# DFT patch tokens, multi-head attention and gated expert feed-forward for eight samples

A Trainium2 kernel in raw Bass, and a series of changes to it. Each change is traced through the code, then its result is given.

Phase one runs one attention slot of 99 units per sample, and `side_steps` interleaves the other work with it: tokenising a coming pair, projections, values and finishing the previous sample. Every engine walks the same unit list, so each sees the steps in the same order, and outside the prologue and the epilogue numbered steps `g + i` share one PSUM bank through `side_full` and `side_free`. Row maxima for the softmax are computed ahead in three rotating PSUM banks, placed by `MAX_ORDER` and counted by `max_scores` and `max_done`. Each chunk's negated maxima are split into three bf16 parts and fed back by a `shift` step. Phase two runs the gated experts and stores the output, with every cross-engine order made by explicit semaphore waits.

## The inputs

The reference program's inputs, by name, type and shape:

~~~text
x: float32 [8, 64, 128, 64]
txt: float32 [8, 32, 64]
L0_tok_W: float32 [64, 1152]
L0_attn_w_qkv: float32 [192, 64]
L0_attn_w_proj: float32 [64, 64]
L0_attn_b_proj: float32 [64]
L0_ffn_gate_w: float32 [64, 8]
L0_ffn_gate_b: float32 [8]
L0_ffn_W1: float32 [8, 64, 128]
L0_ffn_b1: float32 [8, 128]
L0_ffn_W2: float32 [8, 128, 64]
L0_ffn_b2: float32 [8, 64]
~~~

## The kernel

This version passes the check below. Parts that the changes do not touch are left out, as marked.

~~~python
from contextlib import ExitStack
import concourse.bass as bass
from concourse import mybir
F32 = mybir.dt.float32
BF16 = mybir.dt.bfloat16
I32 = mybir.dt.int32
ALU = mybir.AluOpType
ACT = mybir.ActivationFunctionType
AX = mybir.AxisListType
P = 128
B, C, T, V = 8, 64, 128, 64
TXT = 32
D = 64
PATCH, STRIDE = 16, 8
NPATCH = T // STRIDE
NFREQ = PATCH // 2 + 1
IMG = V * NPATCH
L = IMG + TXT
H, DH = 4, 16
E, HID = 8, 128
PAIRS = B // 2
CH = L // 3
NCH = 3
QTP = IMG // P + 1
LP = QTP * P
KT = IMG // P
HALF = IMG // 2
SCALE = float(DH) ** -0.5
EPS = 1e-5
ROWS = 6 * DH
QC = [slice(0, 3 * P), slice(3 * P, 6 * P), slice(6 * P, L)]
QW = [q.stop - q.start for q in QC]
WQ = max(QW)
UPC = 1 + KT * H
UNITS = NCH * UPC
GROUPS = NCH * KT
TPC = 3
QR = H * TPC
Q_TILES = [TPC, TPC, TPC - 1]
MAX_OF = [2 * H * n + 1 for n in Q_TILES]
MAX_OF[-1] += NCH
MAXU = sum(MAX_OF) + NCH
PARTS = [(0, 0), (0, 1), (1, 0), (0, 2), (1, 1), (2, 0)]
C_ID, C_CENTRE, C_MEAN, C_FOLD, C_ORDER, C_TAIL, C_DFT = 0, 128, 256, 384, 448, 456, 488
TOK_ROWS = 2 * NFREQ
TOK_DIMS = P // TOK_ROWS
TOK_TILES = -(-D // TOK_DIMS)
C_COLS = C_DFT + 2 * 8 * TOK_DIMS
AT_VALUES = [0, 3]
AT_RECIP = 8
AT_NORMALISE = [24, 26, 28]
AT_FINISH = [27, 30, 33]
AT_SPREAD = [0, 2, 2]
AT_STACK = [1, 3]
AT_EMBED = [[34, 34, 38, 38, 42, 42, 46, 46], [50, 50, 54, 54, 58, 58, 62, 62]]
AT_VARY = [74, 75, 76]
AT_ROOT = [77, 78, 79, 80]
AT_TOKENISE = [AT_EMBED[0][-1], AT_EMBED[1][-1], 66, 68, 70, 72, AT_VARY[-1], 86, 88, 90]
AT_PROJECT = {"odd": [36, 39, 42], "even": [92, 94, 97]}
AT_FIRST = {"project": [0, 2, 4], "values": [8, 11]}
X_CUTS = 4
X_DMAS = 4 * (X_CUTS + 1) + 1
X_EARLY = 14
AT_LOAD = {"first": [2 + 3 * k for k in range(X_DMAS - X_EARLY)], "load": [30 + 3 * k for k in range(X_DMAS)]}
AT_FFN = 60
SHIFT_AFTER = 3
def max_order():
    order = [(0, 0, i) for i in range(SHIFT_AFTER)] + [(-1, NCH - 1, None)] + [(0, 0, i) for i in range(SHIFT_AFTER, MAX_OF[0])]
    for c in range(1, NCH):
        order += [(0, c, i) for i in range(SHIFT_AFTER)] + [(0, c - 1, None)] + [(0, c, i) for i in range(SHIFT_AFTER, MAX_OF[c])]
    return order
MAX_ORDER = max_order()
SHIFT_INDEX = {c: n + (MAXU if d < 0 else 0) for n, (d, c, i) in enumerate(MAX_ORDER) if i is None}
STARTS = [UPC * QW[0] * c for c in range(NCH)] + [UPC * L]
MAX_START = -41 * WQ
def unit_at(time):
    slot, time = divmod(time, STARTS[-1])
    c = max(c for c in range(NCH) if STARTS[c] <= time)
    return UNITS * slot + UPC * c + (time - STARTS[c]) // QW[c]
MAX_PLACE = [unit_at(MAX_START + STARTS[-1] * n // MAXU) for n in range(MAXU)]
LAST_SHIFT = MAX_PLACE[-1] + 1
def hosted(u, this, following):
    found = []
    for d in (0, 1):
        if not (this, following)[d]:
            continue
        for n, (back, c, i) in enumerate(MAX_ORDER):
            if MAX_PLACE[n] + UNITS * d == u and d + back >= 0:
                found.append((d + back, c, i, n - MAXU * back))
    if this and not following and u == LAST_SHIFT:
        found.append((0, NCH - 1, None, SHIFT_INDEX[NCH - 1]))
    return found
PV_LAG = 2 * H
N_SETUP = 13
SHIFT_DMAS = TPC
N_FFN = 8
PRESETS = 23
USES = {"tokenise": 10, "project": 3, "values": 2, "finish": 3}
def build(nc, x, txt, tok_w, w_qkv, w_proj, b_proj, gate_w, gate_b, w1, b1, w2, b2, consts, out):
    with ExitStack() as ctx:
        def sb(name, shape, dt=F32):
            return ctx.enter_context(nc.sbuf_tensor(name, shape, dt))
        def sem(name):
            return ctx.enter_context(nc.semaphore(name))
        recip_rows = nc.dram_tensor("recip_rows", [H, L], F32, kind="Internal").ap()
        cw_dram = nc.dram_tensor("gates_by_expert", [E, B * L], F32, kind="Internal").ap()
# ... lines 107 to 137 left out
        TILES = 2 * KT + 2
# ... lines 139 to 148 left out
        psum = ctx.enter_context(nc.psum_tensor("bank", [P, 8, 512], F32))
# ... lines 150 to 160 left out
        x_half = [sem("x_half0"), sem("x_half1")]
        side_full = sem("side_full")
        side_free = sem("side_free")
        roots_step = sem("roots_step")
        roots2_step = sem("roots2_step")
        h_copied = sem("h_copied")
        h_stored = sem("h_stored")
        part1_done = sem("part1_done")
        part2_done = sem("part2_done")
        part3_done = sem("part3_done")
        stacked = sem("stacked")
        v_ready = sem("v_ready")
        max_scores = sem("max_scores")
        max_done = sem("max_done")
        neg_max = sem("neg_max")
        neg_found = sem("neg_found")
        neg_step = sem("neg_step")
        shifted = sem("shifted")
        scores_ready = sem("scores_ready")
        exp_done = sem("exp_done")
        pv_done = sem("pv_done")
        o_ready = sem("o_ready")
        o_free = sem("o_free")
        den_moved = sem("den_moved")
        recip_done = sem("recip_done")
        recip_moved = sem("recip_moved")
        recip_spread = sem("recip_spread")
        on_ready = sem("on_ready")
        norm_full = sem("norm_full")
        norm_read = sem("norm_read")
        gate_step = sem("gate_step")
# ... lines 192 to 208 left out
        def sb1(name, shape, dt=F32):
            return phase1.enter_context(nc.sbuf_tensor(name, shape, dt))
        def sbe(name, shape, dt=F32):
            return early.enter_context(nc.sbuf_tensor(name, shape, dt, side="right"))
        qk_part = [sbe(f"part{i}", [P, L], BF16) for i in range(3)]
        xt = [sbe(f"x{i}", [P, NPATCH + 1, 4, V]) for i in range(2)]
        text_in = sbe("text_in", [TXT, 2, D])
# ... lines 216 to 232 left out
        N_HID, N_PROD, FOLDS, STORES, LAG = 4, 2, 3, 5, 2
        cwb = [ctx.enter_context(nc.sbuf_tensor(f"cwb{i}", [P, E, L], F32, side="right")) for i in range(2)]
# ... lines 235 to 238 left out
        out_tail = [sb(f"out_tail{i}", [TXT, 2, D]) for i in range(2)]
        g_values0 = USES["tokenise"] + USES["project"]
        g_slot0 = g_values0 + USES["values"]
        g_slot1 = g_slot0 + USES["values"] + 2 * USES["project"] + USES["tokenise"]
        per_slot = USES["values"] + USES["finish"] + USES["project"]
        per_round = 2 * per_slot + USES["tokenise"]
        g_epilogue = g_slot1 + 2 * per_round + 2 * per_slot - USES["project"] + USES["finish"]
        def slot_plan(odd, q):
            return (2 * q + 1, g_slot1 + per_round * q) if odd else (2 * q + 2, g_slot1 + per_slot + per_round * q)
        def side_steps(u, stages, b, par, q, g):
            ahead = q + 1 if par else q + 2
            order = []
            for i in range(3):
                if "finish" in stages and u == AT_SPREAD[i]:
                    order.append(("spread", i, b - 1, 1 - par, q, g))
            for i in range(2):
                if "following" in stages and u == AT_STACK[i] + (AT_FIRST["project"][-1] if "first" in stages else 0):
                    order.append(("stack", i, b + 1, 1 - par, q + 1, g))
            if u == AT_RECIP and "finish" in stages:
                order.append(("recip", 0, b - 1, 1 - par, q, g))
            if "load" in stages and u in AT_LOAD["load"]:
                order.append(("load", AT_LOAD["load"].index(u), None, None, q + 2, g))
            if "first" in stages and u in AT_LOAD["first"]:
                order.append(("load", X_EARLY + AT_LOAD["first"].index(u), None, None, 1, g))
            if "first" in stages and u == AT_FFN:
                order.append(("ffn", 0, None, None, None, g))
            for name, stage, at, t, tpar, pair in (
                    ("first", "project", AT_FIRST["project"], b + 1, 1 - par, q + 1),
                    ("first", "values", AT_FIRST["values"], b + 1, 1 - par, q + 1),
                    ("values", "values", AT_VALUES, b + 1, 1 - par, q + 1),
                    ("finish", "finish", AT_FINISH, b - 1, 1 - par, q),
                    ("tokenise", "tokenise", AT_TOKENISE, None, None, q + 2),
                    ("project", "project", AT_PROJECT["odd" if par else "even"], b + 2, par, ahead)):
                if name in stages:
                    if stage == "finish" and u in AT_NORMALISE:
                        order.append(("normalise", AT_NORMALISE.index(u), t, tpar, pair, g))
                    if stage == "tokenise":
                        for i in range(2):
                            for part, at_part in enumerate(AT_EMBED[i][:-1]):
                                if u == at_part:
                                    order.append(("embed", (i, part), None, None, pair, g))
                    if stage == "tokenise" and u in AT_VARY[:-1]:
                        order.append(("vary", AT_VARY.index(u), None, None, pair, g))
                    if u in at:
                        order.append((stage, at.index(u), t, tpar, pair, g))
                    if stage == "tokenise":
                        if u in AT_ROOT:
                            order.append(("root", 1 + AT_ROOT.index(u), None, None, pair, g))
                    g = g + USES[stage]
            return order
        def max_steps(u, stages, b, par):
            return [("maxima" if i is not None else "shift", (c, i, n), b + d, par ^ d, None, None)
                    for d, c, i, n in hosted(u, True, "following" in stages)]
        NORM = [("centre", 0), ("centre", 1), ("centre", 2), ("roots", 0), ("newton", 0), ("newton", 1), ("newton", 2),
                ("parts", 0), ("scale", 0), ("scale", 1), ("scale", 2), ("gates", 0)] \
            + [("choose", i) for i in range(6)] + [("turn", 0)]
        FIRST_NORM = dict(zip([50, 51, 52, 54, 55, 56, 57, 58, 60, 62, 64, 66, 68, 70, 72, 74, 76, 78, 81],
                              [[step] for step in NORM]))
        NEXT = ("following", "values")
        BESIDE = {0: ("following", "first", "tokenise", "project"), "odd": NEXT + ("load", "project", "finish"),
                  "even": NEXT + ("project", "finish", "tokenise"), 5: NEXT + ("project", "finish"),
                  6: NEXT + ("finish",), 7: ("finish",)}
        def run_phase1(eng, attend_unit, side, after_slot, norm_step=None, weigh_unit=None):
            def slot(b, par, q, g, stages):
                for u in range(UNITS):
                    attend_unit(b, par, u, g)
                    for step in max_steps(u, stages, b, par):
                        side(*step)
                    if weigh_unit:
                        weigh_unit(b, par, u, g)
                    for step in side_steps(u, stages, b, par, q, g):
                        side(*step)
                    if isinstance(b, int) and b == B - 1 and norm_step:
                        for name, i in FIRST_NORM.get(u, []):
                            norm_step(eng, name, i, 0)
                after_slot(b, par)
            for i in range(USES["tokenise"]):
                for j in range(7 if i < 2 else 0):
                    side("embed", (i, j), None, None, 0, 0)
                for j in range(2 if i == 6 else 0):
                    side("vary", j, None, None, 0, 0)
                side("tokenise", i, None, None, 0, 0)
                for j in range(4 if i == 6 else 0):
                    side("root", 1 + j, None, None, 0, 0)
            for i in range(USES["project"]):
                side("project", i, 0, 0, 0, USES["tokenise"])
            for i in range(2):
                side("stack", i, 0, 0, 0, 0)
            for i in range(USES["values"]):
                side("values", i, 0, 0, 0, g_values0)
            for u in range(MAX_PLACE[0], 0):
                for _, c, i, n in hosted(u, True, False):
                    side("maxima" if i is not None else "shift", (c, i, n), 0, 0, None, None)
            slot(0, 0, -1, g_slot0, BESIDE[0])
            for q in range(2):
# ... lines 334 to 343 left out
        def at_least(eng, s, value):
            if not isinstance(value, int) or value > 0:
                eng.wait_ge(s, value)
        def in_prologue(g):
            return isinstance(g, int) and g < g_values0
        def in_epilogue(g):
            return isinstance(g, int) and g == g_epilogue
        def step_bank(i, g):
            return banks[(g + i) % 8] if in_prologue(g) else banks[6] if in_epilogue(g) else side_bank
        def all_free(i, g):
            return in_prologue(g) and g + i in (1, 2, 4, 5, 8, 9, 11, 12)
        def full(eng, i, g):
            eng.wait_ge(side_full, g + i + 1)
            return step_bank(i, g)
        def freed(eng, i, g):
            at_least(eng, side_free, g + i + 1)
        def max_slot(t, c, i, n):
            if isinstance(t, int) and t == B - 1 and (c, i) == (NCH - 1, None):
                return MAXU * B - 1, 0, MAXU * B - 1
            t, n = (t + 1, n - MAXU) if n >= MAXU else (t, n)
            at = MAXU * t + n - 1
            if isinstance(t, int) and t == 0:
                at = n if n < SHIFT_AFTER else n - 1
                return at, n % 3, at - 1 if n in (SHIFT_AFTER + 1, SHIFT_AFTER + 2) else at - 2
            return at, n % 3, at if n == 0 else at - 2
        ROOT_STEPS = 16
        chunk = [slice(c * CH, (c + 1) * CH) for c in range(NCH)]
        NORM_TILES = [slice(P * t, min(P * t + P, L)) for t in range(KT + 1)]
        WIDE = 3 * P
        wide = [slice(WIDE * i, min(WIDE * i + WIDE, L)) for i in range(NCH)]
        def token_variances(bank, squares, part):
            for t in range(3 * part, 3 * part + 3):
                tokens = NORM_TILES[t]
                rows = slice(0, tokens.stop - tokens.start)
                last = nc.tensor.matmul(bank[rows, 2 * t:2 * t + 2], squares[:, tokens], mean[:, 0:P:D],
                                        start=True, stop=True)
            return last
        def first_guess(dve, bank, done, n):
            v, t = root_work[:, 0, :], root_work[:, 1, :]
            base = ROOT_STEPS * n
            full, tail = slice(0, 2 * KT), slice(2 * KT, 2 * KT + 2)
            nc.vector.tensor_scalar(v[:, full], bank[:, full], EPS, None, ALU.add).then_inc(done, 1)
            nc.vector.tensor_scalar(v[0:TXT, tail], bank[0:TXT, tail], EPS, None, ALU.add).then_inc(done, 1)
            dve.wait_ge(done, base + 2)
            nc.vector.tensor_scalar(t.bitcast(I32), v.bitcast(I32), 1, None, ALU.arith_shift_right).then_inc(done, 1)
            dve.wait_ge(done, base + 3)
            nc.vector.tensor_scalar(roots.bitcast(I32)[:, :], t.bitcast(I32), -1, 0x5F3759DF, ALU.mult, ALU.add)\
              .then_inc(done, 1)
        def newton_step(dve, k, done, n):
            v, t, y = root_work[:, 0, :], root_work[:, 1, :], roots[:, :]
            step = ROOT_STEPS * n + 4 + 3 * k
            dve.wait_ge(done, step)
            nc.vector.tensor_tensor(t, y, y, ALU.mult).then_inc(done, 1)
            dve.wait_ge(done, step + 1)
            nc.vector.scalar_tensor_tensor(out=t, in0=v, scalar=-0.5, in1=t, op0=ALU.mult, op1=ALU.mult)\
              .then_inc(done, 1)
            dve.wait_ge(done, step + 2)
            nc.vector.scalar_tensor_tensor(out=y, in0=t, scalar=1.5, in1=y, op0=ALU.add, op1=ALU.mult)\
              .then_inc(done, 1)
        def split_roots(dve, done, n):
            t, y = root_work[:, 1, :], roots[:, :]
            step = ROOT_STEPS * n + 13
            dve.wait_ge(done, step)
            nc.vector.tensor_copy(root_part[:, 0, :], y).then_inc(done, 1)
            dve.wait_ge(done, step + 1)
            nc.vector.tensor_tensor(t, y, root_part[:, 0, :], ALU.subtract).then_inc(done, 1)
            dve.wait_ge(done, step + 2)
            nc.vector.tensor_copy(root_part[:, 1, :], t).then_inc(done, 1)
            dve.wait_ge(done, step + 3)
            return nc.vector.tensor_tensor(root_part[:, 2, :], t, root_part[:, 1, :], ALU.subtract)
        def spread_roots(bank, i):
            for t in range(3 * i, 3 * i + 3):
                tokens = NORM_TILES[t]
                n = tokens.stop - tokens.start
                for part in range(3):
                    for bp in range(2):
                        col = 2 * t + bp
                        last = nc.tensor.matmul(bank[D * bp:D * bp + D, tokens.start - WIDE * i:tokens.stop - WIDE * i],
                                                root_part[0:n, part, col:col + 1].broadcast_to([n, D]),
                                                ident_half[0:n, 0:n], start=(part == 0), stop=(part == 2),
                                                skip_group_check=True)
            return last
        PER_PAIR = NCH * E
        NORM_FILLS = 2 * NCH + 3
        ROOTS, GATES, TURN = NCH, 2 * NCH + 1, 2 * NCH + 2
        CHOICE = 17
        order = cst[:, C_ORDER:C_ORDER + E]
        def norm_bank(p, fill):
            return banks[4 + fill % 3] if isinstance(p, int) and p == 0 else banks[7]
        def over_slots(ap):
            return ap.unsqueeze(1).broadcast_to([P, TILES, E])
        def over_experts(ap):
            return ap.broadcast_to([P, TILES, E])
        def norm_scalar(act, name, i, p):
            if name == "centre":
                act.wait_ge(norm_full, NORM_FILLS * p + i + 1)
                src = norm_bank(p, i)[:, 0:CH]
                nc.scalar.activation(xc[:, chunk[i]], src, ACT.Copy)
                nc.scalar.activation(sq[:, chunk[i]], src, ACT.Square).then_inc(norm_read, 1)
            elif (name, i) == ("choose", 1):
                act.wait_ge(gate_step, CHOICE * p + 2)
                nc.scalar.activation(gate_e[:, :, :], gate_e[:, :, :], ACT.Exp).then_inc(gate_exp, 1)
        v = nc.vector
        lg = logits[:, :, :]
        CHOOSE = [
# ... lines 449 to 516 left out
        def norm_tensor(pe, name, i, p):
# ... lines 518 to 523 left out
            if name == "centre":
                if i == 0:
                    if p == 0:
                        pe.wait_ge(max_done, MAXU * B)
                    elif p == 1:
                        pe.wait_ge(side_free, g_epilogue)
# ... lines 530 to 552 left out
        def store_gates(sp, p):
            sp.wait_ge(norm_read, NORM_FILLS * (p + 1))
            for bp in range(2):
                first = L * (2 * p + bp)
                sp.dma_start(cw_dram[:, first:first + IMG].rearrange("e (t j) -> t e j", t=KT),
                             cw_t[D * bp:D * bp + D, :]).then_inc(cw_stored, 16)
            sp.dma_start(cw_dram.rearrange("e (b l) -> b e l", b=B)[2 * p:2 * p + 2, :, IMG:L], cw_tail[:, :])\
              .then_inc(cw_stored, 16)
            sp.wait_ge(cw_stored, 16 * 3 * (p + 1))
        def load_x(eng, pair, k):
            if k < 4 * X_CUTS:
                (bp, th), cut = divmod(k // X_CUTS, 2), k % X_CUTS
# ... lines 565 to 577 left out
        def load_first_x(eng):
            for half, (first, n) in enumerate(((0, NPATCH // 2 + 1), (NPATCH // 2 + 1, NPATCH // 2 - 1))):
                for bp in range(2):
                    for th in range(2):
                        eng.dma_start(xt[bp][C * th:C * th + C, first:first + n, :, :],
                                      x[bp].rearrange("c (j h t) v -> h c j t v", h=2, t=4)[th, :, first:first + n])\
                           .then_inc(x_half[half], 16)
            for bp in range(2):
                for th in range(2):
                    eng.dma_start(xt[bp][C * th:C * th + C, NPATCH, :, :],
                                  x[bp][:, T - 1:T, :].broadcast_to([C, 4, V])).then_inc(x_half[1], 16)
            eng.dma_start(text_in[:, :, :], txt[0:2].rearrange("b t d -> t b d")).then_inc(x_half[1], 16)
        def load_ffn(eng):
            for half in range(2):
                rows = slice(D * half, D * half + D)
                eng.dma_start(proj_bias[rows, :], b_proj.rearrange("(n o) -> n o", o=1)).then_inc(ffn_loaded, 16)
                eng.dma_start(gate_sb[rows, :], gate_w).then_inc(ffn_loaded, 16)
                eng.dma_start(w1_sb[rows, :, :], w1.rearrange("e c n -> c e n")).then_inc(ffn_loaded, 16)
            eng.dma_start(gate_bias[:, :], gate_b.rearrange("(o e) -> o e", o=1).broadcast_to([P, E]))\
               .then_inc(ffn_loaded, 16)
            eng.dma_start(w2_sb[:, :, :], w2.rearrange("e n c -> n e c")).then_inc(ffn_loaded, 16)
        AT_NORM = {}
        for m, step in zip([0, 1, 2, 3, 4, 4, 5, 5, 6, 7, 8, 9, 10, 11, 12, 13, 14, 15, 16], NORM):
            AT_NORM.setdefault(m, []).append(step)
        AT_FOLD = [4, 9, 12]
        AT_CLOSE = {3: ("recip", 0), 6: ("normalise", 0), 7: ("normalise", 1), 8: ("normalise", 2),
# ... lines 604 to 619 left out
        with nc.Block() as block:
            @block.sync
            def _(sp):
                load_first_x(sp)
                def stack_parts(t, par, products):
                    for n in products:
                        a, k = PARTS[n]
                        rows = slice(n, ROWS, len(PARTS))
                        sp.dma_start(qs[par][rows, :, 0:L], qk_part[a][0:D, :]).then_inc(stacked, 16)
                        if t > 0:
                            sp.dma_start(ks[par][rows, :, 0:L], qk_part[k][D:P, :]).then_inc(stacked, 16)
                def attend_unit(b, par, u, g):
                    pass
                def side(stage, i, t, par, pair, g):
                    if (stage, i) == ("spread", 0):
                        sp.wait_ge(o_free, NCH * (t + 1))
# ... lines 636 to 657 left out
                    elif stage == "shift":
                        c = i[0]
                        at, _, _ = max_slot(t, *i)
                        sp.wait_ge(max_done, at + 1)
                        for j in range(TPC):
                            first = WQ * c + P * j
# ... lines 664 to 674 left out
                    elif stage == "finish" and i == 2 and par == 1:
# ... lines 676 to 678 left out
                        if not (isinstance(t, int) and t == B - 1):
                            sp.wait_ge(h_stored, 16 * (pair + 1))
                            sp.dma_start(h_res[:, :], h_new[:, :]).then_inc(h_copied, 16)
                run_phase1(nc.sync, attend_unit, side, lambda b, par: None,
                           lambda eng, name, i, p: store_gates(sp, p) if name == "turn" else None)
                def load_gates(p, chunks=range(NCH)):
                    at_least(sp, y_read, PER_PAIR * (p - 1))
                    for c in chunks:
                        for bp in range(2):
                            src = cw_dram.rearrange("e (b l) -> b e l", b=B)[2 * p + bp, :, chunk[c]]
                            sp.dma_start(cwb[p % 2][D * bp:D * bp + D, :, chunk[c]],
                                         src.unsqueeze(0).broadcast_to([D, E, CH])).then_inc(cw_loaded[p % 2][c], 16)
                def store(p):
                    sp.wait_ge(out_read, FOLDS * (p + 1))
                    for bp in range(2):
                        rows = out[2 * p + bp, 0:IMG, :].rearrange("(v t o) c -> o v t c", t=KT, o=2)
                        for o in range(2):
                            sp.dma_start(rows[o], outs[p % 2][V * o:V * o + V, :, bp, :]).then_inc(out_stored, 16)
                    sp.dma_start(out[2 * p:2 * p + 2, IMG:L, :].rearrange("b t c -> t b c"), out_tail[p % 2][:, :, :])\
                      .then_inc(out_stored, 16)
# ... lines 699 to 707 left out
                    if p + 1 < PAIRS:
                        store_gates(sp, p + 1)
                        load_gates(p + 1)
                    if p == 0:
                        side("finish", USES["finish"] - 1, B - 1, 1, PAIRS - 1, g_epilogue)
                store(PAIRS - 1)
                sp.wait_ge(out_stored, 16 * STORES * PAIRS)
            @block.gpsimd
            def _(pool):
                def side(stage, i, t, par, pair, g):
                    if stage == "project":
                        pool.wait_ge(part2_done, NCH * t + i + 1)
                        at_least(pool, stacked, 16 * 12 * t)
                        nc.gpsimd.tensor_tensor(qk_part[2][:, chunk[i]], qk_rest[:, chunk[i]], qk_part[1][:, chunk[i]],
                                                ALU.subtract).then_inc(part3_done, 1)
                    elif stage == "maxima" and i[1] == MAX_OF[i[0]] - 1:
                        c = i[0]
                        k = NCH * t + c
                        kinds = slice(0, 1) if c < NCH - 1 else slice(1, 3)
                        pool.wait_ge(neg_found, k + 1)
                        nc.gpsimd.tensor_copy(neg_part[:, kinds, :, 0, :], negm[:, kinds, :, :]).then_inc(neg_step, 1)
                        pool.wait_ge(neg_step, 3 * k + 1)
                        nc.gpsimd.tensor_tensor(neg_rest[:, kinds, :, :], negm[:, kinds, :, :],
                                                neg_part[:, kinds, :, 0, :], ALU.subtract).then_inc(neg_step, 1)
                        pool.wait_ge(neg_step, 3 * k + 2)
                        nc.gpsimd.tensor_copy(neg_part[:, kinds, :, 1, :], neg_rest[:, kinds, :, :]).then_inc(neg_step, 1)
                        pool.wait_ge(neg_step, 3 * k + 3)
                        nc.gpsimd.tensor_tensor(neg_part[:, kinds, :, 2, :], neg_rest[:, kinds, :, :],
                                                neg_part[:, kinds, :, 1, :], ALU.subtract).then_inc(neg_max, 1)
                    elif stage == "normalise":
                        pool.wait_ge(recip_spread, 16 * H * (t + 1))
                        pool.wait_ge(side_free, g)
                        nc.gpsimd.tensor_tensor(on[:, chunk[i]], ot[par][:, chunk[i]], recip[:, chunk[i]], ALU.mult)\
                          .then_inc(on_ready, 1)
                run_phase1(nc.gpsimd, lambda b, par, u, g: None, side, lambda b, par: None)
                def product(p, c, e):
                    n = PER_PAIR * p + E * c + e
                    dst = acc[p % 2][:, chunk[c]]
                    if (c, e) == (0, 0):
                        at_least(pool, out_full, FOLDS * (p - 1))
                    pool.wait_ge(y_read, n + 1)
                    if e > 0:
                        pool.wait_ge(summed, n)
                    nc.gpsimd.tensor_tensor(dst, h2_all[:, p, chunk[c]] if e == 0 else dst, prod[:, n % N_PROD, :],
                                            ALU.add).then_inc(summed, 1)
                run_phase2(nc.gpsimd, product, lambda eng, name, i, p: None, lambda p, i: None, side)
            @block.scalar
            def _(act):
                act.dma_start(cst[:, :], consts).then_inc(setup_loaded, 16)
                for n, (first, dims) in enumerate(((0, TOK_DIMS * (TOK_TILES - 1)), (TOK_DIMS * (TOK_TILES - 1), D))):
                    rows = tok_w[first:dims, :].rearrange("(n d) (r c) -> (d r) n c", c=C, n=TOK_TILES - 1 if n == 0 else 1)
                    act.dma_start(tok_in[0:rows.shape[0], (TOK_TILES - 1) * n:(TOK_TILES - 1) * n + rows.shape[1], :], rows).then_inc(setup_loaded, 16)
# ... lines 760 to 774 left out
                for i in range(2):
                    rows = slice(D * i, D * i + D)
                    nc.scalar.activation(vT[rows, i, :], banks[0][rows, P:P + D], ACT.Copy)
                nc.scalar.activation(biases[:, :], banks[0][:, 2 * P:2 * P + 2 * E], ACT.Copy)
                nc.scalar.activation(projT[:, :], banks[0][:, P + D:P + 2 * D], ACT.Copy).then_inc(setup_done, 1)
                def evacuate_o(b, par, qc):
                    act.wait_ge(o_ready, NCH * b + qc + 1)
                    nc.scalar.activation(ot[par][:, QC[qc]], o_bank[:, 0:QW[qc]], ACT.Copy).then_inc(o_free, 1)
                def attend_unit(b, par, u, g):
# ... lines 784 to 795 left out
                    if r == 6 and qc > 0:
                        evacuate_o(b, par, qc - 1)
                def side(stage, i, t, par, pair, g):
                    if stage == "project":
                        bank = full(act, i, g)
# ... lines 801 to 830 left out
                def product(p, c, e):
                    n = PER_PAIR * p + E * c + e
                    act.wait_ge(hid_full, n + 1)
                    at_least(act, y_full, n - N_HID + 1)
                    first = 2 * (n % 2)
                    nc.scalar.activation(hid[:, n % N_HID, :, :], psum[:, first:first + 2, 0:CH], ACT.Gelu,
                                         bias=b1_sb[:, e:e + 1]).then_inc(gelu_done, 1)
                def evacuate_out(p, i):
                    act.wait_ge(out_full, FOLDS * p + i + 1)
                    at_least(act, out_stored, 16 * STORES * (p - 1))
                    if i < 2:
                        to = outs[p % 2][:, 4 * i:4 * i + 4, :, :].rearrange("p t b c -> p (t b c)")
                        nc.scalar.activation(to, banks[6], ACT.Copy).then_inc(out_read, 1)
                    else:
                        nc.scalar.activation(out_tail[p % 2][:, :, :].rearrange("p b c -> p (b c)"),
                                             banks[6][0:TXT, 0:P], ACT.Copy).then_inc(out_read, 1)
# ... lines 847 to 850 left out
            def _(dve):
# ... lines 852 to 854 left out
                for i in range(2):
                    nc.vector.memset(v_tiles[i][:, :, :, :], 0.0).then_inc(preset, 1)
                    nc.vector.memset(v_tail[i][:, :], 0.0).then_inc(preset, 1)
                    nc.vector.memset(ks[i][ROWS:ROWS + 3, :, :], 1.0).then_inc(preset, 1)
                nc.vector.memset(negm[:, :, :, :], 0.0).then_inc(preset, 1)
                nc.vector.memset(neg_part[:, :, :, :, :], 0.0).then_inc(preset, 1)
                nc.vector.memset(recip[:, :], 0.0).then_inc(preset, 1)
                dve.wait_ge(preset, 12)
# ... lines 863 to 873 left out
                def side(stage, i, t, par, pair, g):
# ... lines 875 to 878 left out
                    elif stage == "maxima":
                        c, i, n = i
                        at, place, _ = max_slot(t, c, i, n)
                        nt = Q_TILES[c]
                        full_units = 2 * H * nt
                        dve.wait_ge(max_scores, at + 1)
                        src = max_bank[place]
                        parts = max_parts[:, c, :, :].rearrange("p (k h) n -> p k h n", h=H)
                        if i < full_units:
                            h, j = divmod(i // 2, nt)
                            nc.vector.tensor_reduce(max_parts[:, c, H * j + h, i % 2:i % 2 + 1], src[:, :], AX.X, ALU.max)\
                              .then_inc(max_done, 1)
                        elif i == full_units:
                            nc.vector.tensor_reduce(max_parts[:, c, 0:H * nt, 2],
                                                    src[:, 0:H * nt * TXT].rearrange("p (e l) -> p e l", l=TXT),
                                                    AX.X, ALU.max).then_inc(max_done, 1)
                        else:
                            e = i - full_units - 1
                            nc.vector.tensor_reduce(max_tail[:, e:e + 1], src[:, 0:CH], AX.X, ALU.max)\
                              .then_inc(max_done, 1)
                        if i == MAX_OF[c] - 1:
                            dve.wait_ge(max_done, at + 1)
                            kinds = slice(0, 1) if c < NCH - 1 else slice(1, 3)
                            last = nc.vector.tensor_reduce(negm[:, kinds.start, 0:nt, :], parts[:, 0:nt, :, :], AX.X,
                                                           ALU.max, negate=True)
                            if c == NCH - 1:
                                for h in range(H):
                                    rows = slice(32 * h, 32 * h + 32)
                                    last = nc.vector.tensor_reduce(negm[rows, 2, nt, h:h + 1], max_tail[rows, :],
                                                                   AX.X, ALU.max, negate=True)
                            last.then_inc(neg_found, 1)
                    elif stage == "shift":
                        c = i[0]
                        at, place, _ = max_slot(t, *i)
                        k = NCH * t + c
                        dve.wait_ge(max_scores, at + 1)
                        at_least(dve, shifted, 16 * SHIFT_DMAS * k)
                        nc.vector.tensor_copy(m_part[:, :], max_bank[place][0:3 * QR, 0:P]).then_inc(max_done, 1)
                    elif stage == "project":
                        dve.wait_ge(part1_done, NCH * t + i + 1)
                        at_least(dve, part3_done, NCH * t)
                        at_least(dve, stacked, 16 * 12 * t)
                        nc.vector.tensor_tensor(qk_rest[:, chunk[i]], step_bank(i, g)[:, 0:CH], qk_part[0][:, chunk[i]],
                                                ALU.subtract).then_inc(side_free, 1)
                        freed(dve, i, g)
                        nc.vector.tensor_copy(qk_part[1][:, chunk[i]], qk_rest[:, chunk[i]]).then_inc(part2_done, 1)
                    elif stage == "tokenise" and i == 1:
                        bank = full(dve, i, g)
                        at_least(dve, h_copied, 16 * pair)
                        nc.vector.tensor_copy(h_new[:, HALF:IMG], bank[:, :]).then_inc(side_free, 1)
                    elif stage == "tokenise" and i == 6:
                        first_guess(dve, full(dve, i, g), roots_step, pair)
                    elif stage == "root" and i < 4:
                        newton_step(dve, i - 1, roots_step, pair)
                    elif stage == "root":
                        split_roots(dve, roots_step, pair).then_inc(side_free, 1)
                    elif stage == "tokenise" and i > 6:
                        bank, tokens = full(dve, i, g), wide[i - 7]
                        nc.vector.tensor_tensor(xn[:, tokens], xc[:, tokens], bank[:, 0:tokens.stop - tokens.start],
                                                ALU.mult).then_inc(side_free, 1)
                    elif stage == "finish":
                        bank = full(dve, i, g)
                        rows = slice(D * par, D * par + D)
                        dve.wait_ge(h_copied, 16 * (pair + 1))
                        dve.wait_ge(ffn_loaded, 16 * N_FFN)
                        nc.vector.scalar_tensor_tensor(out=h_res[rows, chunk[i]], in0=bank[rows, 0:CH],
                                                       scalar=proj_bias[rows, :], in1=h_res[rows, chunk[i]],
                                                       op0=ALU.add, op1=ALU.add).then_inc(side_free, 1)
                def attend_unit(b, par, u, g):
                    pass
# ... lines 949 to 966 left out
            def _(pe):
# ... lines 968 to 1016 left out
                def weigh_unit(b, par, u, g):
                    chunk_of, step = divmod(u - PV_LAG, UPC)
                    if chunk_of >= 0 and step % H == 0 and step < H * KT:
                        heads_times_v(b, par, KT * chunk_of + step // H, g)
                def embed(bank, half, part):
                    next_block, t4 = divmod(part, 4)
                    first = NPATCH // 2 * half + next_block
                    for bp in range(2):
                        last = nc.tensor.matmul(bank[D * bp:D * bp + D, :], tok_m[:, part, :],
                                                xt[bp][:, first:first + NPATCH // 2, t4, :],
                                                start=(part == 0), stop=(part == 7), skip_group_check=True)
                    return last
                def side(stage, i, t, par, pair, g):
                    rows = None if par is None else slice(D * par, D * par + D)
                    if stage == "maxima":
# ... lines 1032 to 1039 left out
                        def queries(h, j):
                            first = P * (TPC * c + j)
                            return qs[par][0:ROWS, h, first:first + P]
# ... lines 1043 to 1059 left out
                    if stage == "shift":
                        c = i[0]
                        at, place, free = max_slot(t, *i)
                        pe.wait_ge(max_done, free)
                        pe.wait_ge(neg_max, NCH * t + c + 1)
                        bank = max_bank[place]
                        last = nc.tensor.matmul(bank[0:3 * QR, 0:P],
# ... lines 1067 to 1074 left out
                    if stage == "embed":
                        half, part = i
                        if part == 0:
                            if pair == 0:
                                pe.wait_ge(x_half[half], 16 * (4, 9)[half])
                            elif half == 0:
                                pe.wait_ge(x_loaded, 16 * X_DMAS * pair)
                            if not all_free(half, g):
                                freed(pe, half - 1, g)
# ... lines 1084 to 1124 left out
                def second_layer(n):
                    p, m = divmod(n, PER_PAIR)
                    pe.wait_ge(gelu_done, n + 1)
                    if n == 0:
                        pe.wait_ge(norm_read, NORM_FILLS)
                    at_least(pe, y_read, n - 1)
                    for bp in range(2):
                        last = nc.tensor.matmul(banks[4 + n % 2][D * bp:D * bp + D, 0:CH], w2_sb[:, m % E, :],
                                                hid[:, n % N_HID, bp, :], start=True, stop=True)
                    last.then_inc(y_full, 1)
# ... lines 1135 to 1149 left out
                def product(p, c, e):
                    n = PER_PAIR * p + E * c + e
                    for k in range(2):
                        if n % 2 == 0:
                            first_layer(n + k)
                        elif n > 1:
                            second_layer(n - 3 + k)
# ... lines 1157 to 1193 left out
_INS = ["x", "txt", "L0_tok_W", "L0_attn_w_qkv", "L0_attn_w_proj", "L0_attn_b_proj", "L0_ffn_gate_w",
        "L0_ffn_gate_b", "L0_ffn_W1", "L0_ffn_b1", "L0_ffn_W2", "L0_ffn_b2"]
def kernel(**inputs):
    import numpy as np
    import concourse.bacc as bacc
    from concourse.bass_utils import run_bass_kernel_spmd
    nc = bacc.Bacc("TRN2", target_bir_lowering=False, num_devices=1)
    arrays = {f"in_{name}": np.ascontiguousarray(inputs[name]) for name in _INS}
    arrays["in_constants"] = constants()
    args = [nc.dram_tensor(n, a.shape, mybir.dt.from_np(a.dtype), kind="ExternalInput").ap() for n, a in arrays.items()]
    out = nc.dram_tensor("out_0", (B, L, D), F32, kind="ExternalOutput").ap()
    build(nc, *args, out)
    return run_bass_kernel_spmd(nc, [arrays], core_ids=[0]).results[0]["out_0"]
~~~

## The check

Each version is built for the chip and then run in the instruction-level simulator with its race detector on. The run must end, and the outputs must be finite and agree with the reference within bounds. A version can fail by a data race (a PSUM bank conflict among them), a semaphore race, a deadlock, NaN or inf, wrong values, a read of memory that it has not written, or a refusal by the build. The simulator fills memory that was never written with NaN and refuses most reads of bytes that still belong to an earlier tile.

## Change 1, to the kernel above

~~~diff
--- before.py
+++ after.py
@@ -282,6 +282,9 @@
                     if u in at:
                         order.append((stage, at.index(u), t, tpar, pair, g))
                     if stage == "tokenise":
+                        for i in range(2):
+                            if u in AT_EMBED[i][:-1]:
+                                order.append(("embed", (i, AT_EMBED[i].index(u)), None, None, pair, g))
                         if u in AT_ROOT:
                             order.append(("root", 1 + AT_ROOT.index(u), None, None, pair, g))
                     g = g + USES[stage]
@@ -363,8 +366,8 @@
             t, n = (t + 1, n - MAXU) if n >= MAXU else (t, n)
             at = MAXU * t + n - 1
             if isinstance(t, int) and t == 0:
-                at = n if n < SHIFT_AFTER else n - 1
-                return at, n % 3, at - 1 if n in (SHIFT_AFTER + 1, SHIFT_AFTER + 2) else at - 2
+                at = n if n < 2 else n - 1
+                return at, n % 3, at - 1 if n in (3, 4) else at - 2
             return at, n % 3, at if n == 0 else at - 2
         ROOT_STEPS = 16
         chunk = [slice(c * CH, (c + 1) * CH) for c in range(NCH)]
@@ -722,7 +725,7 @@
                                                 ALU.subtract).then_inc(part3_done, 1)
                     elif stage == "maxima" and i[1] == MAX_OF[i[0]] - 1:
                         c = i[0]
-                        k = NCH * t + c
+                        k = NCH * (t + 1 if i[2] >= MAXU else t) + c
                         kinds = slice(0, 1) if c < NCH - 1 else slice(1, 3)
                         pool.wait_ge(neg_found, k + 1)
                         nc.gpsimd.tensor_copy(neg_part[:, kinds, :, 0, :], negm[:, kinds, :, :]).then_inc(neg_step, 1)
@@ -898,6 +901,7 @@
                               .then_inc(max_done, 1)
                         if i == MAX_OF[c] - 1:
                             dve.wait_ge(max_done, at + 1)
+                            step = 4 * (NCH * t + c)
                             kinds = slice(0, 1) if c < NCH - 1 else slice(1, 3)
                             last = nc.vector.tensor_reduce(negm[:, kinds.start, 0:nt, :], parts[:, 0:nt, :, :], AX.X,
                                                            ALU.max, negate=True)
~~~

The change adds a second place where `side_steps` queues `embed` steps, writes 2 in place of `SHIFT_AFTER` in `max_slot`, and derives Pool's `k` from `i[2]`, adding an unused `step`. Two things are to be checked: whether `max_slot` returns the `max_done` counts that `MAX_ORDER` produces for the first batch, and whether each `embed` part is issued exactly once per half, before its closing `tokenise` step.

`max_order()` still lists three maxima and then `(-1, NCH - 1, None)` at n = 3. In the first batch that shift is absent, because `hosted` asks for `d + back >= 0`, so n = 0, 1, 2, 4, 5 are the first five steps, with true `at` 0, 1, 2, 3, 4. The edited `max_slot` returns 0, 1, 1, 3, 4.

DVE's `dve.wait_ge(max_scores, at + 1)` is therefore 2 for n = 1 and 2 again for n = 2. PE's scores of n = 1 satisfy it, so DVE's `tensor_reduce` for n = 2 reads `max_bank[2]` with nothing ordering it behind PE's third scores in that bank. The Trainium skill's PSUM page says such accesses are not arbitrated. Step n = 5 is short too: it reuses `max_bank[2]` at `max_done` 2 where 3 is needed.

At u = 46 `embed` `(0, 6)` is queued before `tokenise` 0 and again after it, a second fault. It comes later: `MAX_PLACE[2]` is -47, in the loop that precedes `slot(0, 0, ...)`.

Verdict: it fails with a data race.

Result: the version failed with a data race.

~~~text
PsumBankConflict: PSUM bank conflict (core 0): DVE READ(bank) and the earlier PE WRITE(bank) both use PSUM bank 6, partitions 0-31, and nothing orders them: the earlier instruction is PE instruction #141 and engine DVE is only synchronized with PE instructions through #140. Two engines may not access one 2048-byte PSUM bank within the same 32-partition quadrant at the same time, reads included and whether or not their bytes overlap (here partitions 0-127 on PE and 0-127 on DVE): the bank is one single-ported RAM per partition and the hardware does not arbitrate. On trn2 the NEFF runs to completion and NRT reports TRAINIUM_NC_ERROR_TYPE_PSUM_COLLISION (NRT_EXEC_COMPLETED_WITH_ERR, code 1004), a colliding read can return corrupted data and a colliding Activation or DVE write is mostly dropped; measured for every pairing of a PE write, an Activation read or write and a DVE read or write in one block, clean across quadrants and across banks. Order the two with a semaphore wait, or put them on different banks. (neuron-cc's scheduler fences such pairs, in a pass concourse does not run; Tile serializes the accesses to each PSUM bank.)
[cut]
~~~

## Change 2, to the kernel above

~~~diff
--- before.py
+++ after.py
@@ -52,7 +52,7 @@
 AT_FINISH = [27, 30, 33]
 AT_SPREAD = [0, 2, 2]
 AT_STACK = [1, 3]
-AT_EMBED = [[34, 34, 38, 38, 42, 42, 46, 46], [50, 50, 54, 54, 58, 58, 62, 62]]
+AT_EMBED = [list(range(34, 49, 2)), list(range(50, 65, 2))]
 AT_VARY = [74, 75, 76]
 AT_ROOT = [77, 78, 79, 80]
 AT_TOKENISE = [AT_EMBED[0][-1], AT_EMBED[1][-1], 66, 68, 70, 72, AT_VARY[-1], 86, 88, 90]
@@ -63,11 +63,10 @@
 X_EARLY = 14
 AT_LOAD = {"first": [2 + 3 * k for k in range(X_DMAS - X_EARLY)], "load": [30 + 3 * k for k in range(X_DMAS)]}
 AT_FFN = 60
-SHIFT_AFTER = 3
 def max_order():
-    order = [(0, 0, i) for i in range(SHIFT_AFTER)] + [(-1, NCH - 1, None)] + [(0, 0, i) for i in range(SHIFT_AFTER, MAX_OF[0])]
+    order = [(0, 0, 0), (0, 0, 1), (-1, NCH - 1, None)] + [(0, 0, i) for i in range(2, MAX_OF[0])]
     for c in range(1, NCH):
-        order += [(0, c, i) for i in range(SHIFT_AFTER)] + [(0, c - 1, None)] + [(0, c, i) for i in range(SHIFT_AFTER, MAX_OF[c])]
+        order += [(0, c, 0), (0, c, 1), (0, c - 1, None)] + [(0, c, i) for i in range(2, MAX_OF[c])]
     return order
 MAX_ORDER = max_order()
 SHIFT_INDEX = {c: n + (MAXU if d < 0 else 0) for n, (d, c, i) in enumerate(MAX_ORDER) if i is None}
@@ -173,7 +172,6 @@
         max_scores = sem("max_scores")
         max_done = sem("max_done")
         neg_max = sem("neg_max")
-        neg_found = sem("neg_found")
         neg_step = sem("neg_step")
         shifted = sem("shifted")
         scores_ready = sem("scores_ready")
@@ -272,16 +270,14 @@
                 if name in stages:
                     if stage == "finish" and u in AT_NORMALISE:
                         order.append(("normalise", AT_NORMALISE.index(u), t, tpar, pair, g))
-                    if stage == "tokenise":
-                        for i in range(2):
-                            for part, at_part in enumerate(AT_EMBED[i][:-1]):
-                                if u == at_part:
-                                    order.append(("embed", (i, part), None, None, pair, g))
                     if stage == "tokenise" and u in AT_VARY[:-1]:
                         order.append(("vary", AT_VARY.index(u), None, None, pair, g))
                     if u in at:
                         order.append((stage, at.index(u), t, tpar, pair, g))
                     if stage == "tokenise":
+                        for i in range(2):
+                            if u in AT_EMBED[i][:-1]:
+                                order.append(("embed", (i, AT_EMBED[i].index(u)), None, None, pair, g))
                         if u in AT_ROOT:
                             order.append(("root", 1 + AT_ROOT.index(u), None, None, pair, g))
                     g = g + USES[stage]
@@ -363,8 +359,8 @@
             t, n = (t + 1, n - MAXU) if n >= MAXU else (t, n)
             at = MAXU * t + n - 1
             if isinstance(t, int) and t == 0:
-                at = n if n < SHIFT_AFTER else n - 1
-                return at, n % 3, at - 1 if n in (SHIFT_AFTER + 1, SHIFT_AFTER + 2) else at - 2
+                at = n if n < 2 else n - 1
+                return at, n % 3, at - 1 if n in (3, 4) else at - 2
             return at, n % 3, at if n == 0 else at - 2
         ROOT_STEPS = 16
         chunk = [slice(c * CH, (c + 1) * CH) for c in range(NCH)]
@@ -720,20 +716,6 @@
                         at_least(pool, stacked, 16 * 12 * t)
                         nc.gpsimd.tensor_tensor(qk_part[2][:, chunk[i]], qk_rest[:, chunk[i]], qk_part[1][:, chunk[i]],
                                                 ALU.subtract).then_inc(part3_done, 1)
-                    elif stage == "maxima" and i[1] == MAX_OF[i[0]] - 1:
-                        c = i[0]
-                        k = NCH * t + c
-                        kinds = slice(0, 1) if c < NCH - 1 else slice(1, 3)
-                        pool.wait_ge(neg_found, k + 1)
-                        nc.gpsimd.tensor_copy(neg_part[:, kinds, :, 0, :], negm[:, kinds, :, :]).then_inc(neg_step, 1)
-                        pool.wait_ge(neg_step, 3 * k + 1)
-                        nc.gpsimd.tensor_tensor(neg_rest[:, kinds, :, :], negm[:, kinds, :, :],
-                                                neg_part[:, kinds, :, 0, :], ALU.subtract).then_inc(neg_step, 1)
-                        pool.wait_ge(neg_step, 3 * k + 2)
-                        nc.gpsimd.tensor_copy(neg_part[:, kinds, :, 1, :], neg_rest[:, kinds, :, :]).then_inc(neg_step, 1)
-                        pool.wait_ge(neg_step, 3 * k + 3)
-                        nc.gpsimd.tensor_tensor(neg_part[:, kinds, :, 2, :], neg_rest[:, kinds, :, :],
-                                                neg_part[:, kinds, :, 1, :], ALU.subtract).then_inc(neg_max, 1)
                     elif stage == "normalise":
                         pool.wait_ge(recip_spread, 16 * H * (t + 1))
                         pool.wait_ge(side_free, g)
@@ -898,6 +880,7 @@
                               .then_inc(max_done, 1)
                         if i == MAX_OF[c] - 1:
                             dve.wait_ge(max_done, at + 1)
+                            step = 4 * (NCH * t + c)
                             kinds = slice(0, 1) if c < NCH - 1 else slice(1, 3)
                             last = nc.vector.tensor_reduce(negm[:, kinds.start, 0:nt, :], parts[:, 0:nt, :, :], AX.X,
                                                            ALU.max, negate=True)
@@ -906,7 +889,17 @@
                                     rows = slice(32 * h, 32 * h + 32)
                                     last = nc.vector.tensor_reduce(negm[rows, 2, nt, h:h + 1], max_tail[rows, :],
                                                                    AX.X, ALU.max, negate=True)
-                            last.then_inc(neg_found, 1)
+                            last.then_inc(neg_step, 1)
+                            dve.wait_ge(neg_step, step + 1)
+                            nc.vector.tensor_copy(neg_part[:, kinds, :, 0, :], negm[:, kinds, :, :]).then_inc(neg_step, 1)
+                            dve.wait_ge(neg_step, step + 2)
+                            nc.vector.tensor_tensor(neg_rest[:, kinds, :, :], negm[:, kinds, :, :],
+                                                    neg_part[:, kinds, :, 0, :], ALU.subtract).then_inc(neg_step, 1)
+                            dve.wait_ge(neg_step, step + 3)
+                            nc.vector.tensor_copy(neg_part[:, kinds, :, 1, :], neg_rest[:, kinds, :, :]).then_inc(neg_step, 1)
+                            dve.wait_ge(neg_step, step + 4)
+                            nc.vector.tensor_tensor(neg_part[:, kinds, :, 2, :], neg_rest[:, kinds, :, :],
+                                                    neg_part[:, kinds, :, 1, :], ALU.subtract).then_inc(neg_max, 1)
                     elif stage == "shift":
                         c = i[0]
                         at, place, _ = max_slot(t, *i)
~~~

The change spaces `AT_EMBED` two units apart, queues `embed` by `index` after `tokenise`, places each shift after two maxima instead of three, and moves the `neg_part` split from Pool to DVE. Two things are to be checked: whether `max_order` and `max_slot` agree on the first batch's counts, and whether the `neg_step` waits match four increments per chunk with `neg_max` rising once.

`max_order` now puts the absent shift of the first batch at n = 2, so n = 0, 1, 3, 4, 5, 6 have true positions 0 to 5, and `n if n < 2 else n - 1` returns those. Banks rotate by n % 3. Step 3 reuses bank 0 after position 0 and waits for `at - 1` = 1; step 4 reuses bank 1 after position 1 and waits for 2. Step 5 is the first in bank 2, and step 6 follows step 3 and waits for `at - 2` = 3. Each bank has been read before it is written.

Per chunk, the last reduce, a copy, a subtract and a copy raise `neg_step`: four, matching `step = 4 * (NCH * t + c)` and the waits `step + 1` to `step + 4`. The final subtract raises `neg_max` once, which PE's shift awaits as `NCH * t + c + 1`. DVE's next close waits on `max_scores` past that shift, so `neg_part` is not overwritten under PE.

The `AT_EMBED` units are distinct, so `index` gives parts 0 to 6 before the closes at 48 and 64.

Verdict: it passes the check.

Result: the version passed the check.

## Change 3, to the kernel above

~~~diff
--- before.py
+++ after.py
@@ -52,7 +52,7 @@
 AT_FINISH = [27, 30, 33]
 AT_SPREAD = [0, 2, 2]
 AT_STACK = [1, 3]
-AT_EMBED = [[34, 34, 38, 38, 42, 42, 46, 46], [50, 50, 54, 54, 58, 58, 62, 62]]
+AT_EMBED = [list(range(34, 49, 2)), list(range(50, 65, 2))]
 AT_VARY = [74, 75, 76]
 AT_ROOT = [77, 78, 79, 80]
 AT_TOKENISE = [AT_EMBED[0][-1], AT_EMBED[1][-1], 66, 68, 70, 72, AT_VARY[-1], 86, 88, 90]
~~~

The change replaces the paired units in `AT_EMBED` by units two apart, so the closing entries that `AT_TOKENISE` takes become 48 and 64. Two things are to be checked: whether the steps that share `side_bank` keep the order that the `side_full` and `side_free` counts assume, and whether `side_steps` queues all eight parts of each half once, in ascending order.

Steps on `side_bank` are numbered `g + i` in the order values, finish, tokenise, project. In an even slot that tokenises their units are 0, 3, then 27, 30, 33, then 48, 64, 66, 68, 70, 72, 76, 86, 88, 90, then 92, 94, 97. In slot 0 the early ones are 0, 2, 4, 8, 11. Both sequences ascend, so issue order equals numbering. Half 0 opens at 34, after the last finish at 33, and its part 0 waits through `freed(pe, half - 1, g)` for `side_free` at g. Half 1 opens at 50, after the close at 48, and waits for g + 1, which is half 0's evacuation. The close at 64 precedes step 2 at 66.

`enumerate(AT_EMBED[i][:-1])` meets 34, 36, ..., 46 and 50, 52, ..., 62, one part per unit, so parts 0 to 6 are queued once each and in ascending order. The eighth entries, 48 and 64, belong to the closing `tokenise` steps, so no part is written behind a close and part 0 alone carries `start`.

Verdict: it passes the check.

Result: the version passed the check.

## Change 4, on top of change 2

~~~diff
--- before.py
+++ after.py
@@ -52,7 +52,7 @@
 AT_FINISH = [27, 30, 33]
 AT_SPREAD = [0, 2, 2]
 AT_STACK = [1, 3]
-AT_EMBED = [list(range(34, 49, 2)), list(range(50, 65, 2))]
+AT_EMBED = [[34, 34, 38, 38, 42, 42, 46, 46], [50, 50, 54, 54, 58, 58, 62, 62]]
 AT_VARY = [74, 75, 76]
 AT_ROOT = [77, 78, 79, 80]
 AT_TOKENISE = [AT_EMBED[0][-1], AT_EMBED[1][-1], 66, 68, 70, 72, AT_VARY[-1], 86, 88, 90]
~~~

The change sets `AT_EMBED` to units that each occur twice, moving the closing units to 46 and 62, while `side_steps` still finds the part with `index`. Two things are to be checked: whether the closing `tokenise` step of each half comes after all its other `embed` parts, and whether every part from 0 to 7 is issued exactly once per half.

`AT_EMBED[0]` is now 34, 34, 38, 38, 42, 42, 46, 46, so `AT_TOKENISE[0]` is 46. `side_steps` tests `if u in at` before `if u in AT_EMBED[i][:-1]`, and the slice keeps one 46. At u = 46 of slot 0 the queue gets `tokenise` 0 and behind it `embed` `(0, 6)`.

PE's close brings `side_full` to g + 1, the value at which `full` admits the reader of half 0. DVE's printed `tokenise` branches begin at `i == 1`, and by the Trainium skill's PSUM page GpSimd and DMA cannot reach PSUM, so by the printed lines that reader is Activation, and a DVE reader in the lines left out would race alike. Part 6's matmuls then write `side_bank`; the waits in `embed` stand under `if part == 0` and do not hold them. PE's write and Activation's read share one bank unordered.

`u in` holds once per unit and `index` returns the first match, so units 34, 38, 42 and 46 yield parts 0, 2, 4 and 6; parts 1, 3 and 5 are not issued there. That second fault spoils sums, which are compared only after the run, so the race is met first.

Verdict: it fails with a data race.

Result: the version failed with a data race.

~~~text
PsumBankConflict: PSUM bank conflict (core 0): Activation READ(bank) and the earlier PE WRITE(bank) both use PSUM bank 7, partitions 0-31, and nothing orders them: the earlier instruction is PE instruction #358 and engine Activation is only synchronized with PE instructions through #357. Two engines may not access one 2048-byte PSUM bank within the same 32-partition quadrant at the same time, reads included and whether or not their bytes overlap (here partitions 0-63 on PE and 0-127 on Activation): the bank is one single-ported RAM per partition and the hardware does not arbitrate. On trn2 the NEFF runs to completion and NRT reports TRAINIUM_NC_ERROR_TYPE_PSUM_COLLISION (NRT_EXEC_COMPLETED_WITH_ERR, code 1004), a colliding read can return corrupted data and a colliding Activation or DVE write is mostly dropped; measured for every pairing of a PE write, an Activation read or write and a DVE read or write in one block, clean across quadrants and across banks. Order the two with a semaphore wait, or put them on different banks. (neuron-cc's scheduler fences such pairs, in a pass concourse does not run; Tile serializes the accesses to each PSUM bank.)
[cut]
~~~
